# A change to a kernel

A Trainium2 kernel in Tile. Each change is traced through the code before it is run; then its result is given, and at the end why.

## The inputs

From the reference program:

~~~python
kernel_name = 'mk_adaln_d1_jaxref_r4_9c84b6'
~~~

The reference program's inputs, by name, type and shape:

~~~text
L0_attn_X: float32 [4, 512, 512]
L0_attn_W_in: float32 [1536, 512]
L0_attn_b_in: float32 [1536]
L0_attn_W_out: float32 [512, 512]
L0_attn_b_out: float32 [512]
L0_ffn_gate_w: float32 [64, 512]
L0_ffn_gu_w: float32 [64, 256, 512]
L0_ffn_dp_w: float32 [64, 512, 128]
L0_ffn_sh_gate_w: float32 [128, 512]
L0_ffn_sh_up_w: float32 [128, 512]
L0_ffn_sh_down_w: float32 [512, 128]
L0_ffn_sh_gate1_w: float32 [1, 512]
L0_c: float32 [4, 512]
L0_wmod: float32 [512, 3072]
~~~

## The kernel

This version passes the check below. Parts that the changes do not touch are left out, as marked.

~~~python
from contextlib import ExitStack
import concourse.bass as bass
from concourse import mybir
from concourse.masks import make_identity
from concourse._compat import with_exitstack
F32 = mybir.dt.float32
FR = mybir.dt.float32r
F16 = mybir.dt.float16
BF = mybir.dt.bfloat16
I32 = mybir.dt.int32
U32 = mybir.dt.uint32
AF = mybir.ActivationFunctionType
ALU = mybir.AluOpType
AX = mybir.AxisListType
PSUM = bass.MemoryType.PSUM
DRAM = bass.MemoryType.DRAM
P = 128
D = 512
KC = 4
NT = 2048
NB = 4
NE = 64
ROW = 528
CAPS = [384] * 4 + [336] * 4 + [304] * 8 + [288] * 8 + [272] * 8 + [256] * 32
@with_exitstack
def adaln_block_kernel(ctx, tc, A, out, caps=CAPS, dbg=None):
    nc = tc.nc
    V, S, G, T = nc.vector, nc.scalar, nc.gpsimd, nc.tensor
    dma = nc.sync.dma_start
    dram = ctx.enter_context(tc.tile_pool(name="dram", bufs=1, space=DRAM))
    keep = ctx.enter_context(tc.tile_pool(name="keep", bufs=1))
    rows_d = [dram.tile([NB, D], F32, name=f"rows{j}") for j in range(6)]
    base_d = dram.tile([NT, D], F32, name="base_d")
    x1_d = dram.tile([NT, D], F32, name="x1_d")
    xs_d = dram.tile([NT, D], F32, name="xs_d")
    table = dram.tile([NT + P, ROW], F32, name="table")
    acc = [dram.tile([NT + P, D], F32, name=f"acc{j}") for j in range(2)]
    ident = keep.tile([P, P], F32, name="ident")
    make_identity(nc, ident)
    ones = keep.tile([P, 1], F32, name="ones")
    V.memset(ones, 1.0)
# ... lines 42 to 63 stand in the diff
    pad_row = keep.tile([P, 1], F32, name="pad_row")
    V.tensor_scalar(pad_row, iota_p, float(NT + 1), None, ALU.add)
    er_f = keep.tile([P, NE], F32, name="er_f")
    er_i = keep.tile([1, NE], I32, name="er_i")
    caps_f = keep.tile([P, NE], F32, name="caps_f")
    dma(caps_f, A["caps"].broadcast_to([P, NE]))
    olist = keep.tile([P, 2, NE], F32, name="olist")
    nov = keep.tile([1, 1], I32, name="nov")
    turn_f = keep.tile([P, 1], F32, name="turn_f")
    V.memset(turn_f, 0.0)
    idx = keep.tile([P, 3, NE], I32, name="idx")
# ... lines 75 to 81 stand in the diff
    def mm3(ps, pairs):
        n = len(pairs)
        for i, (lh, ll, rh, rl) in enumerate(pairs):
# ... lines 85 to 99 stand in the diff
        def staged(nm, src):
            t = big.tile([P, KC, D], F32, name=nm, tag="big")
# ... lines 102 to 115 stand in the diff
            return staged(f"wm{j}", A["wmod"][:, j * D:(j + 1) * D])
        def mod_part(j, wm):
            ps = pm.tile([P, D], F32, name=f"psm{j}", tag="pm")[:NB]
            for k in range(KC):
# ... lines 120 to 128 stand in the diff
            V.scalar_tensor_tensor(ab, sg, -1.0, ab, ALU.add, ALU.mult)
            return ab
        ms = [mod_load(0), mod_load(1)]
        x_pre = {}
        def load_x(t):
            x = wk.tile([P, D], F32, name=f"x{t}", tag="x", bufs=4)
            dma(x, A["X"][t * P:(t + 1) * P])
            x_pre[t] = x
        for t in range(4):
            load_x(t)
        ps = mod_part(0, ms[0])
        V.tensor_copy(sa_r, ps)
        ps = mod_part(1, ms[1])
        V.tensor_scalar(ca_r, ps, 1.0, None, ALU.add)
        pc = pm.tile([P, 2, KC, NB], F32, name="pc", tag="pm")
        for i, r in enumerate((sa_r, ca_r)):
# ... lines 145 to 160 stand in the diff
            V.tensor_tensor(ca_r, ga, ca_r, ALU.mult)
            dma(rows_d[0], ca_r)
            V.tensor_tensor(sa_r, sa_r, bo4, ALU.add)
# ... lines 164 to 173 stand in the diff
        OH = W.tile([P, KC, D], FR, name="OH")
        OL = W.tile([P, KC, D], FR, name="OL")
        gH = W.tile([P, KC, 65], FR, name="gH")
        gL = W.tile([P, KC, 65], FR, name="gL")
        def w_out():
# ... lines 179 to 188 stand in the diff
            G.tensor_tensor(a, tv, cst[:, 0:1].broadcast_to([P, 2, P]), ALU.mult)
            s = wk.tile([P, 2, P], F32, name="rs" + nm, tag="rs")
            G.tensor_tensor(s[:, 0], tv[:, 1], cst[:, 1], ALU.mult)
            G.tensor_tensor(s[:, 1], tv[:, 0], cst[:, 2], ALU.mult)
            G.tensor_tensor(tv, a, s, ALU.add)
        hs, rg, kvs, qs, ac, h2s, th, rl, pos, sel = {}, {}, {}, {}, {}, {}, {}, {}, {}, {}
        def h_prep(b, u):
            mv = sm.tile([P, 2, 2], F32, name=f"mv{b}{u}", tag="mv")
            xs = []
            for i in range(2):
                t = b * 4 + u * 2 + i
                if t not in x_pre:
                    load_x(t)
                x = x_pre[t]
                bs = sm.tile([P, 6], F32, name=f"bs{t}", tag="bs")
                V.bn_stats(bs, x)
                V.bn_aggr(mv[:, i], bs)
                xs.append(x)
            ve = sm.tile([P, 2], F32, name=f"ve{b}{u}", tag="ve")
            V.tensor_scalar(ve, mv[:, :, 1], 1e-5, None, ALU.add)
            rs = sm.tile([P, 2], F32, name=f"rstd{b}{u}", tag="rstd")
            G.tensor_tensor(rs, ve, mhalf[:, :2], ALU.pow)
            hH, hL = hs[b, u] = pair(f"h{b}{u}")
            ns = []
            for i in range(2):
                t = b * 4 + u * 2 + i
                n = wk.tile([P, D], F32, name=f"n{t}", tag="n")
                V.tensor_scalar(n, xs[i], mv[:, i, 0:1], rs[:, i:i + 1], ALU.subtract, ALU.mult)
                ns.append(n)
            for kk in range(2):
                ps = pt.tile([P, 2, 256], F32, name=f"psh{b}{u}{kk}", tag="pt")
                hf = wk.tile([P, 2, 256], F32, name=f"hf{b}{u}{kk}", tag="hf")
                for q in range(2):
                    k = kk * 2 + q
                    for i in range(2):
                        T.transpose(ps[:, q, i * P:(i + 1) * P], ns[i][:, k * P:(k + 1) * P], ident)
                    S.activation(hf[:, q], ps[:, q], AF.Identity, scale=col[:, 1, k, b:b + 1], bias=col[:, 0, k, b:b + 1])
                split(hH[:, kk * 2:kk * 2 + 2], hL[:, kk * 2:kk * 2 + 2], hf, S, V)
            if (b, u) != (0, 0):
                residual(b, u, xs, ns)
            return b, u, xs, ns
        def residual(b, u, xs, ns):
            if b not in rg:
                rg[b] = row(0, b), row(1, b)
            rg1, rg0 = rg[b]
            for i in range(2):
# ... lines 235 to 243 stand in the diff
            hH, hL = hs[b, i // 2]
            tsl = slice(i % 2 * P, i % 2 * P + P)
            jsl = slice(j * D, (j + 1) * D)
            mm3(ps, [(hH[:, k, tsl], hL[:, k, tsl], WH[:, k, jsl], WL[:, k, jsl]) for k in range(KC)])
            return ps
        def qkv(b, i):
            cst = wk.tile([P, 3, P], F32, name=f"cst{b}{i}", tag="cst")
            dma(cst, A["rot"][i * P:(i + 1) * P])
            kt = wk.tile([P, D], F32, name=f"kt{b}{i}", tag="kt")
            V.tensor_tensor(kt, proj(b, i, 1), b_in[:, D:2 * D], ALU.add)
            rope(kt, cst, f"k{b}{i}")
            vt = wk.tile([P, D], F32, name=f"vt{b}{i}", tag="vt")
            V.tensor_tensor(vt, proj(b, i, 2), b_in[:, 2 * D:], ALU.add)
            sq = wk.tile([P, D], BF, name=f"sq{b}{i}", tag="sq", bufs=1)
            ss = sm.tile([P, 1], F32, name=f"ss{b}{i}", tag="ss")
            S.activation(sq, kt, AF.Square, accum_out=ss)
            sc = sm.tile([P, 1], F32, name=f"sc{b}{i}", tag="sc")
            V.tensor_scalar(sc, ss, 1e-24, None, ALU.max)
            rn = sm.tile([P, 1], F32, name=f"rn{b}{i}", tag="rn")
            G.tensor_tensor(rn, sc, mhalf[:, :1], ALU.pow)
            if i == 0:
                kvs[b] = wk.tile([P, D], F32, name=f"kvs{b}", tag="kvs", bufs=1)
# ... lines 266 to 272 stand in the diff
                psa = pm.tile([P, KC], F32, name=f"psa{b}", tag="pm")
                for k in range(KC):
                    T.matmul(psa[:, k:k + 1], kvs[b][:, k * P:(k + 1) * P], ones, start=True, stop=True)
                ac[b] = sm.tile([P, KC], F32, name=f"ac{b}", tag="ac")
                V.tensor_copy(ac[b], psa)
        def out_proj(b, u):
            t0 = b * 4 + u * 2
            nm = f"{b}{u}"
            yH, yL = pair(f"y{nm}")
            for kk in range(2):
                ps = pt.tile([P, 2, 256], F32, name=f"psy{nm}{kk}", tag="pt")
                for q in range(2):
                    k = kk * 2 + q
                    for i in range(2):
                        T.transpose(ps[:, q, i * P:(i + 1) * P], qs[b, u * 2 + i][:, k * P:(k + 1) * P], ident)
                    S.activation(yH[:, k], ps[:, q], AF.Copy, scale=ac[b][:, k:k + 1])
                    V.scalar_tensor_tensor(yL[:, k], ps[:, q], ac[b][:, k:k + 1], yH[:, k].bitcast(F32), ALU.mult, ALU.subtract)
            if u == 0:
                rl[b] = row(2, b), row(3, b), row(4, b)
            rga, rcb, rsb = rl[b]
            for i in range(2):
                t = t0 + i
# ... lines 295 to 303 stand in the diff
                dma(x1_d[t * P:(t + 1) * P], x1)
                bs = sm.tile([P, 6], F32, name=f"bt{t}", tag="bs")
                V.bn_stats(bs, x1)
                m2 = sm.tile([P, 2], F32, name=f"m2{t}", tag="m2")
                V.bn_aggr(m2, bs)
                v2 = sm.tile([P, 1], F32, name=f"v2{t}", tag="v2")
                V.tensor_scalar(v2, m2[:, 1:2], 1e-5, None, ALU.add)
                r2 = sm.tile([P, 1], F32, name=f"r2{t}", tag="r2")
                G.tensor_tensor(r2, v2, mhalf[:, :1], ALU.pow)
                mr = sm.tile([P, 1], F32, name=f"mr{t}", tag="mr")
                V.scalar_tensor_tensor(mr, m2[:, 0:1], -1.0, r2, ALU.mult, ALU.mult)
                S.activation(x1, x1, AF.Identity, scale=r2, bias=mr)
                G.tensor_tensor(x1, x1, rcb, ALU.mult)
                G.tensor_tensor(x1, x1, rsb, ALU.add)
        def route(b, u):
            t0 = b * 4 + u * 2
            nm = f"{b}{u}"
            tH, tL = pair(f"t{nm}")
            for kk in range(2):
                ps = pt.tile([P, 2, 256], F32, name=f"pst{nm}{kk}", tag="pt")
                for q in range(2):
                    k = kk * 2 + q
                    for i in range(2):
                        T.transpose(ps[:, q, i * P:(i + 1) * P], h2s[t0 + i][:, k * P:(k + 1) * P], ident)
# ... lines 328 to 334 stand in the diff
                T.transpose(pl[:, i], lt[:, i * P:(i + 1) * P], ident[:65, :65])
            lg = sm.tile([P, 2, 65], F32, name=f"lg{nm}", tag="lg", bufs=2)
            S.copy(lg, pl)
# ... lines 338 to 344 stand in the diff
                mp = sm.tile([P, NE], F32, name=f"mp{nm}{i}", tag="mp", bufs=2)
                V.match_replace(mp, m8[:, i], lg[:, i, :NE], -3.0e38)
                V.tensor_tensor(sl[:, i], mp, lg[:, i, :NE], ALU.not_equal)
            V.tensor_copy(eid_all[:, bsl], i8)
            ex = sm.tile([P, 2, 8], F32, name=f"ex{nm}", tag="ex")
            V.tensor_tensor(ex, m8, m8[:, :, 0:1].broadcast_to([P, 2, 8]), ALU.subtract)
            S.activation(ex, ex, AF.Exp)
            es = sm.tile([P, 2], F32, name=f"es{nm}", tag="es")
            V.tensor_reduce(es, ex, AX.X, ALU.add)
            V.reciprocal(es, es)
            V.tensor_tensor(w_all[:, bsl], ex, es[:, :, None].broadcast_to([P, 2, 8]), ALU.mult)
            for t in (t0, t0 + 1):
                S.copy(h2s[t][:, D:D + 8], eid_all[:, t])
                S.copy(h2s[t][:, D + 8:D + 16], w_all[:, t])
                dma(table[t * P:(t + 1) * P], h2s[t])
            sg = sm.tile([P, 2], F32, name=f"sgt{nm}", tag="sgt")
            S.activation(sg, lg[:, :, 64], AF.Exp, scale=-1.0)
            V.tensor_scalar(sg, sg, 1.0, None, ALU.add)
            V.reciprocal(sg_all[:, bsl], sg)
            ps_ = pos[b, u] = sm.tile([P, 2, NE], F32, name=f"pos{nm}", tag="pos", bufs=4)
            for i in range(2):
                pp = pm.tile([P, 2, NE], F32, name=f"pp{nm}{i}", tag="pm")
                T.matmul(pp[:, 0], upper, sl[:, i], start=True, stop=True)
                T.matmul(pp[:, 1], onesh, sl[:, i], start=True, stop=True)
                V.tensor_tensor(ps_[:, i], pp[:, 0], cnt, ALU.add)
                V.tensor_tensor(cnt, pp[:, 1], cnt, ALU.add)
# ... lines 371 to 401 stand in the diff
        late = h_prep(0, 0)
        w_in(0)
        scratch_rows()
        residual(*late)
        qkv(0, 0)
        qkv(0, 1)
        h_prep(0, 1)
        w_out()
        qkv(0, 2)
        late_rows()
# ... lines 412 to 418 stand in the diff
            dma(a.rearrange("(a p) d -> p a d", p=P), zt[:, None, :D].broadcast_to([P, 17, D]))
        for b in range(NB):
            n = b + 1
            more = n < NB
            if more:
                qkv(n, 0)
            out_proj(b, 0)
            if more:
                qkv(n, 1)
                if n + 1 < NB:
                    h_prep(n + 1, 0)
            if b:
                place(b - 1, 1)
            route(b, 0)
            out_proj(b, 1)
            if more:
                qkv(n, 2)
            route(b, 1)
            if more:
                qkv(n, 3)
                if n + 1 < NB:
# ... lines 440 to 466 stand in the diff
        pso = pm.tile([P, 2], F32, name="pso", tag="pm")
# ... lines 468 to 489 stand in the diff
        V.tensor_copy(tT, pst)
# ... lines 491 to 506 stand in the diff
        V.memset(zf, 0.0)
        for j in range(2):
            V.tensor_copy(inH[j], zf)
            V.tensor_copy(inL[j], zf)
        c2.enter_context(tc.manual_schedule(engines={mybir.EngineType.SP, mybir.EngineType.PE}))
        def weights(src, nm):
            raw = wp.tile([P, 1536], F32, name=f"raw{nm}", tag="raw")
            dma(raw, src)
            wH = wp.tile([P, 1536], FR, name=f"wH{nm}", tag="wH", bufs=3)
            wL = wp.tile([P, 1536], FR, name=f"wL{nm}", tag="wL", bufs=3)
            split(wH, wL, raw, S, V)
            return wH, wL
        class Unit:
            def __init__(self, nm, cap, par):
                self.nm, self.cap, self.par = nm, cap, par
                self.rows = [min(P, cap - j * P) for j in range((cap + P - 1) // P)]
            def load(self):
                self.g = [ep.tile([P, ROW], F32, name=f"g{self.nm}{j}", tag="g", bufs=8) for j in range(len(self.rows))]
                self.fetch()
            def turn(self):
                nm, g = self.nm, self.g
                self.hH = ep.tile([P, KC, 384], FR, name=f"ehH{nm}", tag="hH", bufs=3)
                self.hL = ep.tile([P, KC, 384], FR, name=f"ehL{nm}", tag="hL", bufs=3)
                for j, R in enumerate(self.rows):
                    ps = pt.tile([P, KC, P], F32, name=f"pe{nm}{j}", tag="pt")
                    for k in range(KC):
                        T.transpose(ps[:, k, :R], g[j][:R, k * P:(k + 1) * P], ident[:R, :R])
                    split(self.hH[:, :, j * P:j * P + R], self.hL[:, :, j * P:j * P + R], ps[:, :, :R], S, V)
# ... lines 535 to 543 stand in the diff
                sil = ep.tile([P, 384], F32, name=f"esil{nm}", tag="sil")
                S.activation(sil[:, :cap], pgs[0][:, :cap], AF.Silu)
                V.tensor_tensor(sil[:, :cap], sil[:, :cap], pgs[1][:, :cap], ALU.mult)
                split(inH[self.par][:, :cap], inL[self.par][:, :cap], sil[:, :cap], S, V)
            def down(self):
# ... lines 549 to 555 stand in the diff
                    self.store(j, o)
        class Shared(Unit):
            def __init__(self, u):
                super().__init__(f"s{u}", 256, u % 2)
                self.u = u
            def fetch(self):
                for j in range(2):
                    t = self.u * 2 + j
                    dma(self.g[j][:, :D], table[t * P:(t + 1) * P, :D])
                if self.u == 0:
                    Shared.w = weights(A["ws"], "s")
                if self.u % 2 == 0:
                    Shared.gb = ep.tile([P, D], F32, name=f"gb{self.u}", tag="gb")
                    dma(Shared.gb, rows_d[5][self.u // 2:self.u // 2 + 1].broadcast_to([P, D]))
                self.row = Shared.gb
            def weigh(self):
                pass
            def ws(self, j):
                return sg_all[:, self.u * 2 + j:self.u * 2 + j + 1]
            def store(self, j, o):
                t = self.u * 2 + j
                x1 = ep.tile([P, D], F32, name=f"sx{t}", tag="sx")
                dma(x1, x1_d[t * P:(t + 1) * P])
                G.tensor_tensor(o, o, self.row, ALU.mult)
                G.tensor_tensor(x1, x1, o, ALU.add)
                dma(xs_d[t * P:(t + 1) * P], x1)
        class Routed(Unit):
            tick = 0
# ... lines 584 to 588 left out
            def fetch(self):
                e = nc.sync.value_load(er_i[:1, self.r:self.r + 1], min_val=0, max_val=NE - 1)
                self.w = weights(A["wp"][bass.ds(e, 1)].rearrange("o p n -> (o p) n"), self.nm)
                for j, R in enumerate(self.rows):
                    G.indirect_dma_start(out=self.g[j][:R], out_offset=None, in_=table, in_offset=self.rows_of(j),
                                         bounds_check=NT + P - 1, oob_is_err=True)
            def weigh(self):
                self.wt = ep.tile([P, 3], F32, name=f"ws{self.r}", tag="ws", bufs=4)
                for j, R in enumerate(self.rows):
                    jk = ep.tile([P, 8], F32, name=f"jk{self.r}{j}", tag="jk")
                    V.scalar_tensor_tensor(jk[:R], self.g[j][:R, D:D + 8], er_f[:R, self.r:self.r + 1],
                                           self.g[j][:R, D + 8:D + 16], ALU.is_equal, ALU.mult, accum_out=self.wt[:R, j:j + 1])
            def ws(self, j):
                return self.wt[:self.rows[j], j:j + 1]
            def store(self, j, o):
                G.indirect_dma_start(out=acc[Routed.tick], out_offset=self.rows_of(j), in_=o[:self.rows[j]], in_offset=None,
                                     bounds_check=NT + P - 1, oob_is_err=True, compute_op=ALU.add)
                Routed.tick ^= 1
        units = [Shared(u) for u in range(8)] + [Routed(r) for r in range(NE)]
        n = len(units)
        for i in range(-3, n + 1):
            if 0 <= i + 3 < n:
                units[i + 3].load()
            if 0 <= i < n:
                units[i].up()
            if 0 <= i + 2 < n:
                units[i + 2].turn()
            if 0 <= i - 1 < n:
                units[i - 1].down()
# ... lines 618 to 626 stand in the diff
            V.tensor_scalar(here, iota_e, turn_f, None, ALU.is_equal)
            pick = op.tile([P, 2], F32, name="pick")
            jk = op.tile([P, NE], F32, name="ojk")
            for j in range(2):
                V.scalar_tensor_tensor(jk, here, 1.0, olist[:, j], ALU.mult, ALU.mult, accum_out=pick[:, j:j + 1])
            V.tensor_scalar(turn_f, turn_f, 1.0, None, ALU.add)
            ei = op.tile([1, 1], I32, name="ei")
            V.tensor_copy(ei, pick[:1, :1])
            e = nc.sync.value_load(ei[:1, :1], min_val=0, max_val=NE - 1)
            raw = op.tile([P, 1536], F32, name="oraw")
            dma(raw, A["wp"][bass.ds(e, 1)].rearrange("o p n -> (o p) n"))
            wH = op.tile([P, 1536], FR, name="owH")
            wL = op.tile([P, 1536], FR, name="owL")
            split(wH, wL, raw, S, V)
            for u in range(8):
                hH = o2.tile([P, KC, 256], FR, name=f"ohH{u}", tag="ohH")
                hL = o2.tile([P, KC, 256], FR, name=f"ohL{u}", tag="ohL")
                for j in range(2):
                    t = u * 2 + j
                    g = o2.tile([P, D], F32, name=f"og{t}", tag="og")
                    dma(g, table[t * P:(t + 1) * P, :D])
                    ps = pt.tile([P, KC, P], F32, name=f"ope{t}", tag="pt")
                    for k in range(KC):
                        T.transpose(ps[:, k], g[:, k * P:(k + 1) * P], ident)
# ... lines 651 to 657 stand in the diff
                sil = o2.tile([P, 256], F32, name=f"osil{u}", tag="osil")
                S.activation(sil, pgs[0], AF.Silu)
                V.tensor_tensor(sil, sil, pgs[1], ALU.mult)
                iH = o2.tile([P, 256], FR, name=f"oiH{u}", tag="oiH")
                iL = o2.tile([P, 256], FR, name=f"oiL{u}", tag="oiL")
                split(iH, iL, sil, S, V)
# ... lines 664 to 677 stand in the diff
        for b in range(NB):
            gb = fp.tile([P, D], F32, name=f"gbf{b}", tag="gb", bufs=2)
            dma(gb, rows_d[5][b:b + 1].broadcast_to([P, D]))
            for i in range(4):
                sl = slice((b * 4 + i) * P, (b * 4 + i + 1) * P)
                a0 = fp.tile([P, D], F32, name=f"a0{b}{i}", tag="a0")
                dma(a0, acc[0][sl])
                a1 = fp.tile([P, D], F32, name=f"a1{b}{i}", tag="a1")
                dma(a1, acc[1][sl])
                x1 = fp.tile([P, D], F32, name=f"xf{b}{i}", tag="xf")
                dma(x1, xs_d[sl])
                V.tensor_tensor(a0, a0, a1, ALU.add)
                V.tensor_tensor(a0, a0, gb, ALU.mult)
                V.tensor_tensor(a0, a0, x1, ALU.add)
                nc.scalar.dma_start(out[sl], a0)
def _lay_out(x, caps=CAPS):
    import numpy as np
    f = np.float32
    perm = np.concatenate([np.arange(0, 256, 2), np.arange(1, 256, 2), np.arange(256, 512)])
    perm3 = np.concatenate([perm, perm + 512, perm + 1024])
    inv = (f(1.0) / f(10000.0) ** (np.arange(0, 256, 2, dtype=f) / f(256))).astype(f)
    ang = np.arange(512, dtype=f)[:, None] * inv[None, :]
    rot = np.stack([np.cos(ang), -np.sin(ang), np.sin(ang)], axis=1).astype(f)
    gu, dp = x["L0_ffn_gu_w"], x["L0_ffn_dp_w"]
    gu = gu.transpose(0, 2, 1).reshape(64, 4, 128, 256).transpose(0, 2, 1, 3).reshape(64, 128, 1024)
    a = {
        "X": x["L0_attn_X"].reshape(2048, 512),
        "WinT": x["L0_attn_W_in"][perm3].T,
        "b_in": x["L0_attn_b_in"][perm3][None],
        "WoutT": x["L0_attn_W_out"].T[perm],
        "b_out": x["L0_attn_b_out"][None],
        "gT": np.concatenate([x["L0_ffn_gate_w"], x["L0_ffn_sh_gate1_w"]]).T,
        "ws": np.concatenate([np.concatenate([x["L0_ffn_sh_gate_w"], x["L0_ffn_sh_up_w"]]).T.reshape(4, 128, 256)
                              .transpose(1, 0, 2).reshape(128, 1024), x["L0_ffn_sh_down_w"].T], axis=1),
        "wp": np.concatenate([gu, dp.transpose(0, 2, 1)], axis=2),
        "cT": x["L0_c"].T,
# ... lines 714 to 718 left out
def kernel(**inputs):
# ... lines 720 to 730 left out
    return r.results[0]["out"].reshape(NB, 512, D)
~~~

## The check

Each version is built for the chip and then run in the instruction-level simulator with its race detector on. The run must end, and the outputs must be finite and agree with the reference within bounds. A version can fail by a data race, a semaphore race, a deadlock, NaN or inf, wrong values, a read of memory that it has not written, or a refusal by the build. The simulator fills memory that was never written with NaN and refuses most reads of bytes that still belong to an earlier tile. Tile gives a tile its slot at its first write; tiles of one tag take their slots in the order in which the code first writes them, while other ready work may be reordered; a deadlock over slots is found when the kernel is built. The race detector takes semaphore waits and drains, with what follows from them, as order. Queue order serves between TensorE's matmuls and transposes, except in the row-tile case below; on another engine it does not order a compute instruction's write after an earlier compute instruction's read, whatever the distance. It also counts as data races, when nothing orders them, two engines on one PSUM bank and 32-partition quadrant, reads included; two matmuls from different row tiles of one tiling mode into one bank and quadrant; and two Pool instructions in which different Q7 cores both read or both write the same 16 partitions, the cores being counted from each operand's start partition. A wait on an engine's compute instruction covers its earlier compute instructions. Most reads of SBUF or PSUM bytes last written under another tensor's name are refused, padding included.

## Change 1, to the kernel above

~~~diff
--- before.py
+++ after.py
@@ -42,22 +42,27 @@
     mhalf = keep.tile([P, 2], F32, name="mhalf")
     V.memset(mhalf, -0.5)
     iota_e = keep.tile([P, NE], F32, name="iota_e")
-    iota_h = keep.tile([P, 192], F16, name="iota_h")
+    iota_r = keep.tile([P, P], F16, name="iota_r")
     iota_p = keep.tile([P, 1], F32, name="iota_p")
+    lo_code = keep.tile([P, P, 8], F16, name="lo_code")
+    hi_code = keep.tile([P, 3, NE, 8], F16, name="hi_code")
+    cnt = keep.tile([P, NE], F32, name="cnt")
     with tc.tile_pool(name="ini", bufs=1) as ini:
-        it = ini.tile([P, 192], I32, name="it")
-        G.iota(it, [[1, 192]], base=0, channel_multiplier=0)
-        V.tensor_copy(iota_h, it)
-        V.tensor_copy(iota_e, it[:, :NE])
+        it = ini.tile([P, 3, NE, 8], I32, name="it")
+        G.iota(it.rearrange("p a b c -> p (a b c)")[:, :P], [[1, P]], base=0, channel_multiplier=0)
+        V.tensor_copy(iota_r, it.rearrange("p a b c -> p (a b c)")[:, :P])
+        V.tensor_copy(iota_e, it.rearrange("p a b c -> p (a b c)")[:, :NE])
+        V.tensor_copy(lo_code, iota_r[:, :, None].broadcast_to([P, P, 8]))
+        G.iota(it, [[1, 3], [-32, NE], [0, 8]], base=32 * (NE - 1), channel_multiplier=0)
+        V.tensor_copy(hi_code, it)
         ip = ini.tile([P, 1], I32, name="ip")
         G.iota(ip, [[1, 1]], base=0, channel_multiplier=1)
         V.tensor_copy(iota_p, ip)
+    V.tensor_scalar(cnt, iota_e, -4096.0, 4096.0 * (NE - 1), ALU.mult, ALU.add)
     upper = keep.tile([P, P], F16, name="upper")
-    V.tensor_scalar(upper, iota_h[:, :P], iota_p, None, ALU.is_gt)
+    V.tensor_scalar(upper, iota_r, iota_p, None, ALU.is_gt)
     onesh = keep.tile([P, P], F16, name="onesh")
     V.memset(onesh, 1.0)
-    cnt = keep.tile([P, NE], F32, name="cnt")
-    V.memset(cnt, 0.0)
     pe = keep.tile([P, 1], F32, name="pe")
     V.tensor_scalar(pe, iota_p, 63.5, -64.0, ALU.is_gt, ALU.mult)
     V.tensor_tensor(pe, pe, iota_p, ALU.add)
@@ -75,7 +80,7 @@
     sg_all = keep.tile([P, 16], F32, name="sg_all")
     eid_all = keep.tile([P, 16, 8], F32, name="eid_all")
     w_all = keep.tile([P, 16, 8], F32, name="w_all")
-    p_all = keep.tile([P, 16, 8], F32, name="p_all")
+    key_all = keep.tile([P, 16, 8], I32, name="key_all")
     def split(hi, lo, src, he, le):
         (S.copy if he is S else he.tensor_copy)(hi, src)
         le.tensor_tensor(lo, src, hi.bitcast(F32), ALU.subtract)
@@ -85,15 +90,17 @@
             T.matmul(ps, lh, rh, start=i == 0, stop=False)
             T.matmul(ps, lh, rl, start=False, stop=False)
             T.matmul(ps, ll, rh, start=False, stop=i == n - 1)
+    pq = ctx.enter_context(tc.tile_pool(name="pq", bufs=4, space=PSUM))
+    pt = ctx.enter_context(tc.tile_pool(name="pt", bufs=2, space=PSUM))
+    pm = ctx.enter_context(tc.tile_pool(name="pm", bufs=2, space=PSUM))
     with ExitStack() as c1:
         W = c1.enter_context(tc.tile_pool(name="weights", bufs=1))
-        wk = c1.enter_context(tc.tile_pool(name="work", bufs=2))
+        tk = c1.enter_context(tc.tile_pool(name="tail", bufs=2))
         sm = c1.enter_context(tc.tile_pool(name="small", bufs=3))
         big = c1.enter_context(tc.tile_pool(name="big", bufs=5))
-        pq = c1.enter_context(tc.tile_pool(name="pq", bufs=3, space=PSUM))
-        pt = c1.enter_context(tc.tile_pool(name="pt", bufs=2, space=PSUM))
-        pm = c1.enter_context(tc.tile_pool(name="pm", bufs=2, space=PSUM))
-        pT = c1.enter_context(tc.tile_pool(name="pT", bufs=1, space=PSUM))
+        front = c1.enter_context(ExitStack())
+        WB = front.enter_context(tc.tile_pool(name="front1", bufs=1, side="right"))
+        wk = front.enter_context(tc.tile_pool(name="front2", bufs=2, side="right"))
         def pair(nm):
             t = big.tile([P, 2, KC, 256], FR, name=nm, tag="big")
             return t[:, 0], t[:, 1]
@@ -102,14 +109,14 @@
             dma(t, src.rearrange("(k p) n -> p k n", p=P))
             return t
         def row(j, b):
-            r = W.tile([P, D], F32, name=f"row{j}_{b}", tag=f"row{j}")
+            r = (WB if j < 2 else W).tile([P, D], F32, name=f"row{j}_{b}", tag=f"row{j}")
             dma(r, rows_d[j][b:b + 1].broadcast_to([P, D]))
             return r
-        cT = W.tile([P, KC, NB], F32, name="cT")
+        cT = WB.tile([P, KC, NB], F32, name="cT")
         dma(cT, A["cT"].rearrange("(k p) b -> p k b", p=P))
-        cs = W.tile([P, KC, NB], F32, name="cs")
+        cs = WB.tile([P, KC, NB], F32, name="cs")
         S.activation(cs, cT, AF.Silu)
-        col = W.tile([P, 2, KC, NB], F32, name="col")
+        col = WB.tile([P, 2, KC, NB], F32, name="col")
         sa_r = wk.tile([NB, D], F32, name="sa_r", tag="kt")
         ca_r = wk.tile([NB, D], F32, name="ca_r", tag="vt")
         def mod_load(j):
@@ -120,9 +127,9 @@
                 T.matmul(ps, cs[:, k], wm[:, k], start=k == 0, stop=k == KC - 1)
             return ps
         def clamp(ps, nm):
-            sg = wk.tile([NB, D], F32, name="sg" + nm, tag="base")
+            sg = wk.tile([NB, D], F32, name="sg" + nm, tag="q1")
             V.tensor_scalar(sg, ps, 0.0, 2.0, ALU.is_ge, ALU.mult)
-            ab = wk.tile([NB, D], F32, name="ab" + nm, tag="base")
+            ab = wk.tile([NB, D], F32, name="ab" + nm, tag="q1")
             V.tensor_copy(ab, ps)
             V.scalar_tensor_tensor(ab, ab, -1.0, ab, ALU.mult, ALU.max)
             V.tensor_scalar(ab, ab, 0.25, None, ALU.max)
@@ -145,16 +152,16 @@
             for k in range(KC):
                 T.transpose(pc[:, i, k], r[:, k * P:(k + 1) * P], ident[:NB, :NB])
         V.tensor_copy(col, pc)
-        WH = W.tile([P, KC, 3 * D], FR, name="WH")
-        WL = W.tile([P, KC, 3 * D], FR, name="WL")
-        b_in = W.tile([P, 3 * D], F32, name="b_in")
+        WH = WB.tile([P, KC, 3 * D], FR, name="WH")
+        WL = WB.tile([P, KC, 3 * D], FR, name="WL")
+        b_in = WB.tile([P, 3 * D], F32, name="b_in")
         def w_in(j):
             jsl = slice(j * D, (j + 1) * D)
             raw = staged(f"wi{j}", A["WinT"][:, jsl])
             for k in range(KC):
                 split(WH[:, k, jsl], WL[:, k, jsl], raw[:, k], S, V)
         def scratch_rows():
-            bo4 = wk.tile([NB, D], F32, name="bo4", tag="q1")
+            bo4 = wk.tile([NB, D], F32, name="bo4", tag="n")
             dma(bo4, A["b_out"].broadcast_to([NB, D]))
             ga = clamp(mod_part(2, mod_load(2)), "a")
             dma(rows_d[2], ga)
@@ -164,10 +171,10 @@
             V.tensor_tensor(sa_r, sa_r, ga, ALU.mult)
             dma(rows_d[1], sa_r)
         def late_rows():
-            r = wk.tile([NB, D], F32, name="r3", tag="q1")
+            r = wk.tile([NB, D], F32, name="r3", tag="n")
             V.tensor_copy(r, mod_part(3, mod_load(3)))
             dma(rows_d[4], r)
-            r = wk.tile([NB, D], F32, name="r4", tag="q1")
+            r = wk.tile([NB, D], F32, name="r4", tag="n")
             V.tensor_scalar(r, mod_part(4, mod_load(4)), 1.0, None, ALU.add)
             dma(rows_d[3], r)
             dma(rows_d[5], clamp(mod_part(5, mod_load(5)), "b"))
@@ -179,10 +186,10 @@
             raw = staged("wo", A["WoutT"])
             for k in range(KC):
                 split(OH[:, k], OL[:, k], raw[:, k], S, V)
-            raw = wk.tile([P, KC, 65], F32, name="graw", tag="q2", bufs=1)
+            raw = wk.tile([P, KC, 65], F32, name="graw", tag="hf")
             dma(raw, A["gT"].rearrange("(k p) n -> p k n", p=P))
             split(gH, gL, raw, S, V)
-        accT = pT.tile([P, 192], F32, name="accT")
+        accT = pq.tile([P, 3, NE], F32, name="accT", tag="pq")
         def rope(t, cst, nm):
             a = wk.tile([P, 2, P], F32, name="ra" + nm, tag="ra")
             tv = t[:, :256].rearrange("p (a d) -> p a d", a=2)
@@ -235,9 +242,8 @@
                 t = b * 4 + u * 2 + i
                 q1 = wk.tile([P, D], F32, name=f"q1{t}", tag="q1")
                 G.tensor_tensor(q1, xs[i], rg0, ALU.add)
-                q2 = wk.tile([P, D], F32, name=f"q2{t}", tag="q2", bufs=1)
-                G.tensor_tensor(q2, ns[i], rg1, ALU.mult)
-                G.tensor_tensor(q1, q1, q2, ALU.add)
+                G.tensor_tensor(ns[i], ns[i], rg1, ALU.mult)
+                G.tensor_tensor(q1, q1, ns[i], ALU.add)
                 dma(base_d[t * P:(t + 1) * P], q1)
         def proj(b, i, j):
             ps = pq.tile([P, D], F32, name=f"ps{j}{b}{i}", tag="pq")
@@ -266,7 +272,7 @@
             V.scalar_tensor_tensor(vt if i else kvs[b], kt, rn, vt, ALU.mult, ALU.mult)
             if i:
                 G.tensor_tensor(kvs[b], kvs[b], vt, ALU.add)
-            qt = qs[b, i] = wk.tile([P, D], F32, name=f"qt{b}{i}", tag="qt", bufs=5)
+            qt = qs[b, i] = tk.tile([P, D], F32, name=f"qt{b}{i}", tag="qt", bufs=4)
             V.tensor_tensor(qt, proj(b, i, 0), b_in[:, :D], ALU.add)
             rope(qt, cst, f"q{b}{i}")
             if i == 3:
@@ -295,9 +301,9 @@
                 tsl = slice(i * P, (i + 1) * P)
                 ps = pq.tile([P, D], F32, name=f"pso{t}", tag="pq")
                 mm3(ps, [(yH[:, k, tsl], yL[:, k, tsl], OH[:, k], OL[:, k]) for k in range(KC)])
-                base = wk.tile([P, D], F32, name=f"base{t}", tag="base")
+                base = tk.tile([P, D], F32, name=f"base{t}", tag="base")
                 dma(base, base_d[t * P:(t + 1) * P])
-                h2 = h2s[t] = wk.tile([P, ROW], F32, name=f"h2{t}", tag="h2", bufs=4)
+                h2 = h2s[t] = tk.tile([P, ROW], F32, name=f"h2{t}", tag="h2", bufs=4)
                 x1 = h2[:, :D]
                 V.tensor_tensor(x1, ps, rga, ALU.mult)
                 V.tensor_tensor(x1, x1, base, ALU.add)
@@ -328,7 +334,7 @@
                 split(tH[:, kk * 2:kk * 2 + 2], tL[:, kk * 2:kk * 2 + 2], ps, S, V)
             psl = pm.tile([P, 256], F32, name=f"psl{nm}", tag="pm")
             mm3(psl[:65], [(gH[:, k], gL[:, k], tH[:, k], tL[:, k]) for k in range(KC)])
-            lt = wk.tile([65, 256], F32, name=f"lt{nm}", tag="lt", bufs=1)
+            lt = tk.tile([65, 256], F32, name=f"lt{nm}", tag="lt", bufs=1)
             S.copy(lt, psl[:65])
             pl = pm.tile([P, 2, 65], F32, name=f"pl{nm}", tag="pm")
             for i in range(2):
@@ -338,7 +344,7 @@
             bsl = slice(t0, t0 + 2)
             m8 = sm.tile([P, 2, 8], F32, name=f"m8{nm}", tag="m8")
             i8 = sm.tile([P, 2, 8], U32, name=f"i8{nm}", tag="i8")
-            sl = sel[b, u] = sm.tile([P, 2, NE], F16, name=f"sel{nm}", tag="sel")
+            sl = sel[b, u] = sm.tile([P, 2, NE], F16, name=f"sel{nm}", tag="sel", bufs=4)
             for i in range(2):
                 V.max(m8[:, i], lg[:, i, :NE])
                 V.max_index(i8[:, i], m8[:, i], lg[:, i, :NE])
@@ -371,31 +377,29 @@
         def place(b, u):
             t0 = b * 4 + u * 2
             nm = f"{b}{u}"
-            bsl = slice(t0, t0 + 2)
-            junk = sm.tile([P, NE], F32, name=f"junk{nm}", tag="junk", bufs=2)
-            for i in range(2):
-                for k in range(8):
-                    t = t0 + i
-                    V.scalar_tensor_tensor(junk, iota_e, eid_all[:, t, k:k + 1], pos[b, u][:, i], ALU.is_equal, ALU.mult,
-                                           accum_out=p_all[:, t, k:k + 1])
-            pi = sm.tile([P, 2, 8], I32, name=f"pi{nm}", tag="pi")
-            V.tensor_copy(pi, p_all[:, bsl])
-            V.tensor_scalar(pi, pi, 127, None, ALU.bitwise_and)
-            lof = sm.tile([P, 2, 8], F32, name=f"lof{nm}", tag="lof")
-            V.tensor_copy(lof, pi)
-            hif = sm.tile([P, 2, 8], F32, name=f"hif{nm}", tag="hif")
-            V.tensor_tensor(hif, p_all[:, bsl], lof, ALU.subtract)
-            V.scalar_tensor_tensor(hif, hif, 0.5, eid_all[:, bsl], ALU.mult, ALU.add)
+            k8 = sm.tile([P, 2, 8], F32, name=f"k8{nm}", tag="k8")
+            for i in range(2):
+                ky = sm.tile([P, NE], F32, name=f"ky{nm}{i}", tag="mp", bufs=2)
+                V.tensor_tensor(ky, pos[b, u][:, i], sel[b, u][:, i], ALU.mult)
+                V.max(k8[:, i], ky)
+            ka = key_all[:, t0:t0 + 2]
+            V.tensor_copy(ka, k8)
+            ki = sm.tile([P, 2, 2, 8], I32, name=f"ki{nm}", tag="ki")
+            V.tensor_scalar(ki[:, 0], ka, 127, None, ALU.bitwise_and)
+            V.tensor_scalar(ki[:, 1], ka, 7, None, ALU.logical_shift_right)
+            kh = sm.tile([P, 2, 2, 8], F16, name=f"kh{nm}", tag="kh")
+            V.tensor_copy(kh, ki)
             for i in range(2):
                 t = t0 + i
                 tok = sm.tile([P, 1], F32, name=f"tok{t}", tag="tok")
                 V.tensor_scalar(tok, iota_p, float(t * P + 1), None, ALU.add)
+                ol = sm.tile([P, P, 8], F16, name=f"ol{t}", tag="ol", bufs=1)
+                V.tensor_tensor(ol, lo_code, kh[:, 0, i, None].broadcast_to([P, P, 8]), ALU.is_equal)
+                S.activation(ol, ol, AF.Copy, scale=tok)
+                oh = sm.tile([P, 3 * NE, 8], F16, name=f"oh{t}", tag="oh", bufs=1)
+                V.tensor_tensor(oh, hi_code.rearrange("p a b c -> p (a b) c"), kh[:, 1, i, None].broadcast_to([P, 3 * NE, 8]), ALU.is_equal)
                 for k in range(8):
-                    oh = sm.tile([P, 192], F16, name=f"oh{t}{k}", tag="oh", bufs=4)
-                    V.tensor_scalar(oh, iota_h, hif[:, i, k:k + 1], None, ALU.is_equal)
-                    ol = sm.tile([P, P], F16, name=f"ol{t}{k}", tag="ol", bufs=4)
-                    V.tensor_scalar(ol, iota_h[:, :P], lof[:, i, k:k + 1], tok, ALU.is_equal, ALU.mult)
-                    T.matmul(accT, ol, oh, start=t == 0 and k == 0, stop=t == 15 and k == 7)
+                    T.matmul(accT.rearrange("p a b -> p (a b)"), ol[:, :, k], oh[:, :, k], start=t == 0 and k == 0, stop=t == 15 and k == 7)
         w_in(1)
         w_in(2)
         dma(b_in, A["b_in"].broadcast_to([P, 3 * D]))
@@ -412,7 +416,7 @@
         h_prep(1, 0)
         qkv(0, 3)
         h_prep(1, 1)
-        zt = wk.tile([P, ROW], F32, name="zt", tag="zt", bufs=1)
+        zt = tk.tile([P, ROW], F32, name="zt", tag="h2", bufs=4)
         tc.keep_in_program_order(V.memset(zt, 0.0))
         dma(table[NT:], zt)
         for a in acc:
@@ -440,27 +444,29 @@
                     h_prep(n + 1, 1)
             place(b, 0)
         place(NB - 1, 1)
-        key = sm.tile([P, NE], F32, name="key", tag="junk", bufs=2)
+        key = sm.tile([P, NE], F32, name="key", tag="mp", bufs=2)
+        V.scalar_tensor_tensor(cnt, iota_e, 4096.0, cnt, ALU.mult, ALU.add)
+        V.tensor_scalar(cnt, cnt, 4096.0 * (NE - 1), None, ALU.subtract)
         V.scalar_tensor_tensor(key, cnt, 64.0, iota_e, ALU.mult, ALU.subtract)
-        mine = sm.tile([P, NE], F32, name="mine", tag="junk", bufs=2)
+        mine = sm.tile([P, NE], F32, name="mine", tag="mp", bufs=2)
         V.tensor_scalar(mine, iota_e, pe, None, ALU.is_equal)
-        kc = sm.tile([P, 1], F32, name="kc", tag="ss")
+        kc = sm.tile([P, 1], F32, name="kc", tag="f1")
         V.scalar_tensor_tensor(mine, mine, 1.0, key, ALU.mult, ALU.mult, accum_out=kc)
-        rank = sm.tile([P, 1], F32, name="rank", tag="sc")
+        rank = sm.tile([P, 1], F32, name="rank", tag="f2")
         V.tensor_scalar(mine, key, kc, None, ALU.is_gt, ALU.add, accum_out=rank)
-        perm = sm.tile([P, NE], F16, name="perm", tag="oh", bufs=4)
-        V.tensor_scalar(perm, iota_h[:, :NE], rank, None, ALU.is_equal)
-        peb = sm.tile([P, P], F16, name="peb", tag="ol", bufs=4)
+        perm = sm.tile([P, NE], F16, name="perm", tag="fo", bufs=3)
+        V.tensor_scalar(perm, iota_r[:, :NE], rank, None, ALU.is_equal)
+        peb = sm.tile([P, P], F16, name="peb", tag="fl", bufs=3)
         V.tensor_scalar(peb, onesh, pe, None, ALU.mult)
         pse = pm.tile([P, NE], F32, name="pse", tag="pm")
         T.matmul(pse, peb[:NE], perm[:NE], start=True, stop=True)
         V.tensor_copy(er_f, pse)
         V.tensor_copy(er_i, pse[:1])
-        cape = sm.tile([P, NE], F32, name="cape", tag="junk", bufs=2)
-        cap1 = sm.tile([P, 1], F32, name="cap1", tag="ss")
+        cape = sm.tile([P, NE], F32, name="cape", tag="mp", bufs=2)
+        cap1 = sm.tile([P, 1], F32, name="cap1", tag="f1")
         V.scalar_tensor_tensor(cape, perm, 1.0, caps_f, ALU.mult, ALU.mult, accum_out=cap1)
         V.tensor_scalar(cape, key, kc, None, ALU.is_equal)
-        nk = sm.tile([P, 1], F32, name="nk", tag="sc")
+        nk = sm.tile([P, 1], F32, name="nk", tag="f2")
         V.scalar_tensor_tensor(cape, cape, 1.0, cnt, ALU.mult, ALU.mult, accum_out=nk)
         ov = sm.tile([P, 1], F16, name="ov", tag="tok")
         V.tensor_tensor(ov, nk, cap1, ALU.is_gt)
@@ -468,22 +474,22 @@
         T.matmul(pso[:, 0:1], upper[:NE], ov[:NE], start=True, stop=True)
         T.matmul(pso[:, 1:2], onesh[:NE], ov[:NE], start=True, stop=True)
         V.tensor_copy(nov, pso[:1, 1:2])
-        orank = sm.tile([P, 1], F32, name="orank", tag="ac")
+        orank = sm.tile([P, 1], F32, name="orank", tag="f3")
         V.tensor_copy(orank, pso[:, 0:1])
-        operm = sm.tile([P, NE], F16, name="operm", tag="oh", bufs=4)
-        V.tensor_scalar(operm, iota_h[:, :NE], orank, None, ALU.is_equal)
+        operm = sm.tile([P, NE], F16, name="operm", tag="fo", bufs=3)
+        V.tensor_scalar(operm, iota_r[:, :NE], orank, None, ALU.is_equal)
         V.tensor_tensor(operm, operm, ov.broadcast_to([P, NE]), ALU.mult)
-        capb = sm.tile([P, P], F16, name="capb", tag="ol", bufs=4)
+        capb = sm.tile([P, P], F16, name="capb", tag="fl", bufs=3)
         V.tensor_scalar(capb, onesh, cap1, None, ALU.mult)
         psv = pm.tile([P, 2, NE], F32, name="psv", tag="pm")
         T.matmul(psv[:, 0], peb[:NE], operm[:NE], start=True, stop=True)
         T.matmul(psv[:, 1], capb[:NE], operm[:NE], start=True, stop=True)
         V.tensor_copy(olist, psv)
-        ident_h = sm.tile([P, P], F16, name="ident_h", tag="ol", bufs=4)
+        ident_h = sm.tile([P, P], F16, name="ident_h", tag="fl", bufs=3)
         V.tensor_copy(ident_h, ident)
-        th = sm.tile([P, 192], F16, name="th", tag="oh", bufs=4)
-        V.tensor_copy(th, accT)
-        tT = wk.tile([NE, 3, P], F16, name="tT", tag="rs")
+        th = sm.tile([P, 192], F16, name="th", tag="fo", bufs=3)
+        V.tensor_copy(th, accT.rearrange("p a b -> p (a b)"))
+        tT = sm.tile([NE, 3, P], F16, name="tT", tag="fz", bufs=1)
         pst = pt.tile([NE, 3, P], F16, name="pst", tag="pt")
         for j in range(3):
             T.transpose(pst[:, j], th[:, j * NE:(j + 1) * NE], ident_h)
@@ -491,16 +497,13 @@
         psi = pm.tile([P, 3, NE], F32, name="psi", tag="pm")
         for j in range(3):
             T.matmul(psi[:, j], tT[:, j], perm[:NE], start=True, stop=True)
-        zi = wk.tile([P, 3, NE], F32, name="zi", tag="ra")
+        zi = sm.tile([P, 3, NE], F32, name="zi", tag="fz", bufs=1)
         V.tensor_scalar(zi, psi, 0.0, pad_row, ALU.is_equal, ALU.mult)
         V.scalar_tensor_tensor(idx, psi, -1.0, zi, ALU.add, ALU.add)
     with ExitStack() as c2:
         wp = c2.enter_context(tc.tile_pool(name="ew", bufs=2))
         ep = c2.enter_context(tc.tile_pool(name="ep", bufs=2))
         fix = c2.enter_context(tc.tile_pool(name="fix", bufs=1))
-        pt = c2.enter_context(tc.tile_pool(name="ept", bufs=2, space=PSUM))
-        pg = c2.enter_context(tc.tile_pool(name="epg", bufs=2, space=PSUM))
-        pd = c2.enter_context(tc.tile_pool(name="epd", bufs=2, space=PSUM))
         inH = [fix.tile([P, 384], FR, name=f"inH{j}") for j in range(2)]
         inL = [fix.tile([P, 384], FR, name=f"inL{j}") for j in range(2)]
         zf = fix.tile([P, 384], F32, name="zf")
@@ -535,9 +538,10 @@
                 self.weigh()
             def up(self):
                 nm, cap, (wH, wL) = self.nm, self.cap, self.w
+                one = pq.tile([P, 2, 256], F32, name=f"pg{nm}", tag="pq") if cap <= 256 else None
                 pgs = []
                 for q in range(2):
-                    ps = pg.tile([P, 384], F32, name=f"pg{nm}{q}", tag=f"pg{q}")
+                    ps = pq.tile([P, D], F32, name=f"pg{nm}{q}", tag="pq") if one is None else one[:, q]
                     mm3(ps[:, :cap], [(wH[:, k * 256 + q * P:k * 256 + q * P + P], wL[:, k * 256 + q * P:k * 256 + q * P + P],
                                        self.hH[:, k, :cap], self.hL[:, k, :cap]) for k in range(KC)])
                     pgs.append(ps)
@@ -549,7 +553,7 @@
                 wH, wL = self.w
                 iH, iL = inH[self.par], inL[self.par]
                 for j, R in enumerate(self.rows):
-                    ps = pd.tile([P, D], F32, name=f"pd{self.nm}{j}", tag="pd")
+                    ps = pm.tile([P, D], F32, name=f"pd{self.nm}{j}", tag="pm")
                     mm3(ps, [(iH[:, j * P:j * P + P], iL[:, j * P:j * P + P], wH[:, 1024:], wL[:, 1024:])])
                     o = ep.tile([P, D], F32, name=f"eo{self.nm}{j}", tag="eo", bufs=4)
                     S.activation(o[:R], ps[:R], AF.Copy, scale=self.ws(j))
@@ -618,9 +622,6 @@
     with ExitStack() as c4:
         op = c4.enter_context(tc.tile_pool(name="ov", bufs=1))
         o2 = c4.enter_context(tc.tile_pool(name="ov2", bufs=2))
-        pt = c4.enter_context(tc.tile_pool(name="opt", bufs=2, space=PSUM))
-        pg = c4.enter_context(tc.tile_pool(name="opg", bufs=1, space=PSUM))
-        pd = c4.enter_context(tc.tile_pool(name="opd", bufs=2, space=PSUM))
         n = nc.values_load(nov[:1, :1], min_val=0, max_val=NE)
         with tc.For_i(0, n, 1):
             here = op.tile([P, NE], F32, name="here")
@@ -651,7 +652,7 @@
                     split(hH[:, :, j * P:(j + 1) * P], hL[:, :, j * P:(j + 1) * P], ps, S, V)
                 pgs = []
                 for q in range(2):
-                    ps = pg.tile([P, 256], F32, name=f"opg{u}{q}", tag=f"pg{q}")
+                    ps = pq.tile([P, 256], F32, name=f"opg{u}{q}", tag="pq")
                     mm3(ps, [(wH[:, k * 256 + q * P:k * 256 + q * P + P], wL[:, k * 256 + q * P:k * 256 + q * P + P],
                               hH[:, k], hL[:, k]) for k in range(KC)])
                     pgs.append(ps)
@@ -664,14 +665,21 @@
                 for j in range(2):
                     t = u * 2 + j
                     past = o2.tile([P, 8], F32, name=f"past{t}", tag="past")
-                    V.tensor_scalar(past, p_all[:, t], pick[:, 1:2], None, ALU.is_ge)
-                    V.tensor_tensor(past, past, w_all[:, t], ALU.mult)
-                    wo = o2.tile([P, 1], F32, name=f"wo{t}", tag="wo")
-                    V.scalar_tensor_tensor(past, eid_all[:, t], pick[:, 0:1], past, ALU.is_equal, ALU.mult, accum_out=wo)
-                    ps = pd.tile([P, D], F32, name=f"opd{t}", tag="pd")
+                    wo = o2.tile([P, 2], F32, name=f"wo{t}", tag="wo")
+                    V.scalar_tensor_tensor(past, eid_all[:, t], pick[:, 0:1], w_all[:, t], ALU.is_equal, ALU.mult, accum_out=wo[:, 0:1])
+                    ki = o2.tile([P, 2, 8], I32, name=f"oki{t}", tag="oki")
+                    V.tensor_scalar(ki[:, 0], key_all[:, t], 4095, None, ALU.bitwise_and)
+                    V.tensor_scalar(ki[:, 1], key_all[:, t], 12, None, ALU.logical_shift_right)
+                    kf = o2.tile([P, 2, 8], F32, name=f"okf{t}", tag="okf")
+                    V.tensor_copy(kf, ki)
+                    V.tensor_scalar(kf[:, 1], kf[:, 1], -1.0, float(NE - 1), ALU.mult, ALU.add)
+                    V.tensor_scalar(kf[:, 0], kf[:, 0], pick[:, 1:2], None, ALU.is_ge)
+                    V.scalar_tensor_tensor(past, kf[:, 1], pick[:, 0:1], kf[:, 0], ALU.is_equal, ALU.mult, accum_out=wo[:, 1:2])
+                    V.tensor_tensor(wo[:, 0:1], wo[:, 0:1], wo[:, 1:2], ALU.mult)
+                    ps = pm.tile([P, D], F32, name=f"opd{t}", tag="pm")
                     mm3(ps, [(iH[:, j * P:(j + 1) * P], iL[:, j * P:(j + 1) * P], wH[:, 1024:], wL[:, 1024:])])
                     o = o2.tile([P, D], F32, name=f"oo{t}", tag="oo")
-                    S.activation(o, ps, AF.Copy, scale=wo)
+                    S.activation(o, ps, AF.Copy, scale=wo[:, 0:1])
                     G.dma_start(acc[0][t * P:(t + 1) * P], o, accum_op=ALU.add)
     with ExitStack() as c3:
         fp = c3.enter_context(tc.tile_pool(name="fin", bufs=4))
~~~

### Trace

1. The diff in order.
   - Constants: `iota_h` becomes `iota_r`, `lo_code`, `hi_code`; `cnt` starts at 4096·(63−e).
   - `p_all` becomes `key_all` (I32).
   - PSUM pools `pq` (4), `pt` (2), `pm` (2) move to kernel scope; `pT` goes, and `accT` takes a `pq` slot.
   - SBUF: `work` is split into `tail` (`tk`) and right-hand `front2` (`wk`), and part of `weights` moves to right-hand `front1` (`WB`).
   - Tags: `clamp` tiles move `base` to `q1`; `bo4`, `r3`, `r4` move `q1` to `n`; `graw` moves `q2` to `hf`; `zt` moves to `h2`.
   - `residual` drops `q2` and multiplies into `ns[i]` in place.
   - `qt` goes from 5 slots to 4; `sel` goes to 4.
   - `place` is rewritten with keys and wide one-hots; tail tiles move to `f1`, `f2`, `f3`, `fo`, `fl`, `fz`.
   - `up`, `down` and the overflow loop use the shared PSUM pools; overflow weights come from `key_all`.

2. Constants. `hi_code[a,b,c] = a − 32b + 2016`, from 0 (a=0, b=63) to 2018 (a=2, b=0). All lie below 2048, so F16 holds them exactly. `it` is written on its first 128 elements, read by two copies at 128 and 64, then rewritten whole; Tile orders the rewrite after those reads. The values are right.

3. Keys. Is the expert recoverable? Position plus 4096·(63−e) is at most 258048+2047, exact in F32. `ky` is zero off the selection. Expert 63 at position 0 also gives key 0, but then seven keys are positive and the eighth maximum is still 0, which decodes to lo=0, hi=0, the correct pair. `key>>7 = 32(63−e) + pos>>7` is at most 2031, so the F16 copy `kh` is exact and equals `hi_code` only at b=e, a=pos>>7. A position of 384 or more matches no a in 0..2, or any other expert, since pos>>7 is at most 15. Column a·64+b is the old 64·hi+e. `tok` reaches 2048, exact in F16. Numbers agree.

4. Count restoration: `iota_e*4096 + cnt` gives 258048+count, and the subtraction leaves count, before `key` reads it. In the overflow loop, `key & 4095` is the position and `63 − (key>>12)` the expert; the two accumulations multiply to the weight or 0. `wo[:, 0:1]` and `wo[:, 1:2]` are both written before the product. Closed.

5. PSUM. 4+2+2 slots of one bank is 8 banks. `accT` takes its slot at its first matmul in `place(0, 0)`, leaving three `pq` slots, the earlier number. In `up` with cap ≤ 256, two groups share a bank. The second group's start clears bits, not data, as the Trainium skill's PSUM page states, and the first group is already finished in TensorE order. The Silu read follows both groups in code, and same-tensor bank accesses by two engines are serialized by Tile. No conflict found.

6. Space, in bytes per partition, padding to 32: keep 10784; `W` 24640; `WB` 59648; `tk` 21760; `sm` 15552; `big` 40960; `wk` 38912. The sum is 212256. The SBUF page gives 224 − 16, about 208 KiB. It fits by a few hundred bytes, tight.

7. `qt` with four slots. At b=0, `qkv(n, 0)` writes a fifth `qt` before `out_proj(0, 0)` in code. Can the readers of `qs[0, 0]` run first? Their transposes need `pt` slots, which do not come from the new `qt`; they are ready work and may move ahead. That stalls but does not by itself close a cycle.

8. Tag `n`, default `bufs=2` of `wk`. Trace the opening: `late = h_prep(0, 0)`, `w_in(0)`, `scratch_rows()`, `residual(*late)`.
   - `h_prep(0, 0)` creates `n0` and `n1` by `n = wk.tile([P, D], F32, name=f"n{t}", tag="n")`, each written by the `V.tensor_scalar` beside it. Both slots are taken.
   - The condition `if (b, u) != (0, 0)` skips `residual` there, so `ns` is returned and kept for the later call.
   - `scratch_rows` now opens with `bo4 = wk.tile([NB, D], F32, name="bo4", tag="n")` and `dma(bo4, ...)`, the third first write of that tag. It needs `n0` or `n1` released.

9. Which accessors hold `n0`? The transposes in `h_prep` finish on their own. The remaining ones are in `residual(*late)`: `G.tensor_tensor(ns[i], ns[i], rg1, ALU.mult)` and `G.tensor_tensor(q1, q1, ns[i], ALU.add)`. The add needs `q1`, written by `G.tensor_tensor(q1, xs[i], rg0, ALU.add)`. With `rg1, rg0 = rg[b]` and `rg[b] = row(0, b), row(1, b)`, `rg0` is a load of `rows_d[1]`.

10. Who writes `rows_d[1]`? `dma(rows_d[1], sa_r)`, after `V.tensor_tensor(sa_r, sa_r, bo4, ALU.add)` and the multiplication by `ga`. So `rows_d[1]` needs `bo4`; `bo4` needs a slot of `n`; each of `n0` and `n1` is released only after its add; that add needs `rg0`, which needs `rows_d[1]`. The cycle is closed.

11. Could a reordering escape? First writes within a tag follow code order, so `bo4` cannot precede `n0` and `n1`. Both old tiles wait on the same row, so neither frees early. Formerly `bo4` used `q1`, whose tiles in this opening did not depend on `n`. The in-place multiply also needs only `rows_d[0]`, which does not help, as the following add still reads `ns[i]`.

12. Remaining places: `r3` and `r4` in `late_rows` also use `n`, after residual calls whose rows are not theirs, so no second cycle there. `zt` on `h2` is the tag's first write and frees after its DMAs. `fz` hands over from `tT` to `zi` only after the `psi` matmuls, which `zi` waits on anyway.

13. Ranking: the arithmetic, banks and bytes hold. The slot cycle on `n` through `bo4`, `rows_d[1]` and `rg0` holds on every schedule and should be found at build time. Forecast: deadlock.

Verdict before the run: it deadlocks (chance of passing: 4 in 100).

### Result

The version deadlocked.

~~~text
DeadlockException: Deadlock detected!
Tile tok3_1845 (needed by I-1846, InstTensorScalarPtr from kernel.py::395) is waiting for a slot of tag 'tok' of pool 'small' (bufs=3); all of that tag's slots are held by tok0_1508, tok1_1523, tok2_1830.
Tile bo4_267 (needed by I-268, InstDMACopy from kernel.py::165) is waiting for a slot of tag 'n' of pool 'front2' (bufs=2); all of that tag's slots are held by n0_233, n1_235.
Tile x4_603 (needed by I-604, InstDMACopy from kernel.py::142) is waiting for a slot of tag 'x' of pool 'front2' (bufs=4); all of that tag's slots are held by x0_162, x1_164, x2_166, x3_168.
Tile row2_1_1625 (needed by I-1626, InstDMACopy from kernel.py::113) is waiting for a slot of tag 'row2' of pool 'weights' (bufs=1); all of that tag's slots are held by row2_0_873.
Tile row0_1_642 (needed by I-643, InstDMACopy from kernel.py::113) is waiting for a slot of tag 'row0' of pool 'front1' (bufs=1); all of that tag's slots are held by row0_0_289.
Tile cst10_786 (needed by I-787, InstDMACopy from kernel.py::257) is waiting for a slot of tag 'cst' of pool 'front2' (bufs=2); all of that tag's slots are held by cst02_499, cst03_656.
If the tiles on a line above must be live at the same time, raise bufs= for their tag or give some of them another tag.
  line 736, in kernel: with tile.TileContext(nc) as tc:
~~~

## Trying a fix

Steps 8 to 10 found this: the `bo4_267` line, with `n0_233` and `n1_235` holding both slots of tag `n`, is that cycle. The repair tried here takes `bo4` off `n`; tag `kvs` is first used later, in `qkv(0, 0)`, and adds no bytes.

~~~diff
--- before.py
+++ after.py
@@ -162,5 +162,5 @@
                 split(WH[:, k, jsl], WL[:, k, jsl], raw[:, k], S, V)
         def scratch_rows():
-            bo4 = wk.tile([NB, D], F32, name="bo4", tag="n")
+            bo4 = wk.tile([NB, D], F32, name="bo4", tag="kvs", bufs=1)
             dma(bo4, A["b_out"].broadcast_to([NB, D]))
             ga = clamp(mod_part(2, mod_load(2)), "a")
~~~

`bo4` now takes an empty slot of 2048 bytes that `kvs[0]` claims later. It is freed by the addition into `sa_r`, which needs neither `n` nor `kvs`, so `rows_d[1]` can be written and `n0`, `n1` released. The space total is unchanged. `r3` and `r4` stay on `n`, behind residuals whose rows exist by then. The risk is a fault hidden behind this one: four `qt` slots, `accT` in `pq`, or the few hundred spare bytes. Chance of passing: 80 in 100.

The patched version passed the check.

The run confirms that the patch cures the fault for the check: the build ends and the outputs agree. The patched version was not run on a chip. All of the change stays except the tag of `bo4`. The price is that the first write of `kvs[0]` must now wait for the addition that reads `bo4`. The doubts over four `qt` slots, `accT` in `pq` and the few hundred spare bytes did not come true in this run.

## Why change 1 failed

The deciding rule is the check's: tiles of one tag are first written in the order of the code, and a slot frees only when its tile's accesses are done. When every slot of the tag is held, a tile whose result each present holder's last reader needs can therefore never get a slot, whatever else is reordered.

Before the change `bo4` stood on `q1`, where `residual` writes its first tile only after `scratch_rows()`. No earlier tile of that tag waited for `rows_d[1]`.

On a chip. The build stops while the instructions are being ordered, so no program exists and nothing reaches a chip.

The trace in hindsight. The forecast was right. Steps 8 to 10 decided it and hold, and step 11 rightly shuts the reordering escape. Its remark that the former `q1` tiles of the opening did not depend on `n` is too wide: the `q1` tiles of `residual(*late)` took in `ns[i]` through `q2`. They come after `bo4` in the code, so they held no slot that it needed.

Recounted: step 6's sums come to 212256, a few hundred bytes below the limit of about 208 KiB; step 3's largest key gives 2031 after the shift; step 2's codes end at 2018.

Step 7's doubt about four `qt` slots is settled by the patched version, which passes with `bufs=4`. Step 12's `r3` and `r4` stay on `n` there too. Step 6's margin was not the stop, as the patched version keeps the same total.

To carry over. When a scratch tile is moved to another tag to save space, list the tiles holding that tag's slots at its first write and follow each one's last reader back to its inputs; if every slot is held by a tile whose last reader needs the moved tile, the build deadlocks.
